# A change to a kernel

A Trainium2 kernel in raw Bass. Each change is traced through the code before it is run; then its result is given, and at the end why.

## The inputs

From the reference program:

~~~python
kernel_name = 'mk_adj_ffn_d4_adj_r2_8b2232'
~~~

The reference program's inputs, by name, type and shape:

~~~text
x: float32 [64, 128, 128]
adj: float32 [64, 128, 128]
L0_gnn_W_rel: float32 [128, 128]
L0_gnn_b_rel: float32 [128]
L0_gnn_W_root: float32 [128, 128]
L0_gnn_ln_gamma: float32 [128]
L0_gnn_ln_beta: float32 [128]
L0_ffn_U_i: float32 [128, 128]
L0_ffn_V_i: float32 [128, 128]
L0_ffn_b_i: float32 [128]
L0_ffn_U_f: float32 [128, 128]
L0_ffn_V_f: float32 [128, 128]
L0_ffn_b_f: float32 [128]
L0_ffn_U_c: float32 [128, 128]
L0_ffn_V_c: float32 [128, 128]
L0_ffn_b_c: float32 [128]
L0_ffn_U_o: float32 [128, 128]
L0_ffn_V_o: float32 [128, 128]
L0_ffn_b_o: float32 [128]
L1_gnn_weight: float32 [256, 128]
L1_gnn_bias: float32 [128]
L1_ffn_Wr: float32 [128, 8]
L1_ffn_br: float32 [8]
L1_ffn_W1: float32 [8, 128, 256]
L1_ffn_b1: float32 [8, 256]
L1_ffn_W2: float32 [8, 256, 128]
L1_ffn_b2: float32 [8, 128]
L1_ffn_gamma: float32 [128]
L1_ffn_beta: float32 [128]
L2_gnn_Wq: float32 [128, 128]
L2_gnn_Wk: float32 [128, 128]
L2_gnn_Wv: float32 [128, 128]
L2_gnn_Wo: float32 [128, 128]
L2_gnn_bo: float32 [128]
L2_ffn_Wr: float32 [128, 8]
L2_ffn_W1s: float32 [128, 512]
L2_ffn_b1s: float32 [512]
L2_ffn_W2s: float32 [512, 128]
L2_ffn_b2s: float32 [128]
L2_ffn_W1p: float32 [8, 128, 512]
L2_ffn_b1p: float32 [8, 512]
L2_ffn_W2p: float32 [8, 512, 128]
L2_ffn_b2p: float32 [8, 128]
L3_gnn_weight: float32 [128, 128]
L3_gnn_bias: float32 [128]
L3_ffn_router_w: float32 [32, 128]
L3_ffn_router_b: float32 [32]
L3_ffn_W1: float32 [32, 128, 32]
L3_ffn_b1: float32 [32, 32]
L3_ffn_W2: float32 [32, 32, 128]
L3_ffn_b2: float32 [32, 128]
~~~

## The kernel

This version passes the check below. Parts that the changes do not touch are left out, as marked.

~~~python
import concourse.bass as bass
from concourse import mybir
from contextlib import ExitStack
FP32 = mybir.dt.float32
INT32 = mybir.dt.int32
UINT32 = mybir.dt.uint32
ALU = mybir.AluOpType
ACT = mybir.ActivationFunctionType
AX = mybir.AxisListType
P = 128
B, T, H = 64, 128, 128
G = 4
NG = B // G
GW = G * T
# ... lines 15 to 20 left out
HD = H // HEADS
HP = 32
HC = P // HP
NC = HEADS // HC
E2, F2 = 8, 512
C2 = F2 // P
E3, F3 = 32, 32
# ... lines 28 to 33 stand in the diff
    depth = max(lag for lag, _ in parts)
    first = depth + 2 + depth % 2
    def one(j):
# ... lines 37 to 39 left out
    for j in range(first):
# ... lines 41 to 47 left out
def in_turn(n, parts):
    depth = max(lag for lag, _ in parts)
    for j in range(n + depth):
        for lag, emit in parts:
            if 0 <= j - lag < n:
                emit(j - lag)
def unrolled(n, parts):
    in_turn(n, [(lag, lambda i, emit=emit: emit(i, i % 2, i // 2)) for lag, emit in parts])
def reused(eng, sem, i, lag, per=1):
    if isinstance(i, int) and i < lag:
        return
    eng.wait_ge(sem, (i - (lag - 1)) * per)
def program(nc, a, out):
    ctx = ExitStack()
    with ctx:
        def sb(name, shape, dt=FP32):
            return ctx.enter_context(nc.sbuf_tensor(name, shape, dt))
# ... lines 65 to 68 left out
        def lb(name, shape, dt=FP32):
            return layers[0].enter_context(nc.sbuf_tensor(name, shape, dt))
# ... lines 71 to 80 left out
        X = sb("X", [P, B * H])
        AT = sb("AT", [P, B * T])
        FEAT = sb("FEAT", [P, B * T])
        AUX = sb("AUX", [P, B * T + B])
        EXP = sb("EXP", [P, 6144])
        BANKS = ctx.enter_context(nc.psum_tensor("BANKS", [P, 8, 512], FP32))
        PS = [BANKS[:, k, :] for k in range(8)]
        ident = sb("ident", [P, P])
        ones = sb("ones", [P, P])
# ... lines 90 to 95 left out
        RS = sb("RS", [P, 2, 5, G])
        STATSB = sb("STATSB", [P, 2, G, 6])
        MVB = sb("MVB", [P, 2, G, 2])
        RSB = sb("RSB", [P, 2, 2, G])
        WA = sb("WA", [P, 2, GW])
        WB = sb("WB", [P, 2, GW])
        WC = sb("WC", [P, 2, GW])
        WD = sb("WD", [P, 2, GW])
        WC2 = sb("WC2", [P, 2, GW])
        WF = sb("WF", [P, 2, GW])
# ... lines 106 to 108 left out
        def cols(t, i, w=GW, at=0, n=None):
            n = w if n is None else n
            return t[:, i * w + at:i * w + at + n] if isinstance(i, int) else t[:, bass.ds(i * w + at, n)]
        def tile(t, k):
            return t[:, k * T:(k + 1) * T]
# ... lines 114 to 143 left out
        def transpose4(pe, ps, src, s_done):
            for k in range(G):
                last = pe.transpose(tile(ps, k), tile(src, k), ident[:])
            last.then_inc(s_done, 1)
        s = setup
        load0 = s.load
        with nc.Block() as block:
            @block.gpsimd
            def _(pool):
# ... lines 153 to 158 left out
                pool.affine_select(out=ident[:], in_=ident[:], compare_op=ALU.not_equal, fill=1.0, base=0,
                                   pattern=[[-1, P]], channel_multiplier=1).then_inc(s.const, 1)
# ... lines 161 to 167 left out
        NMR = sb("NMR", [P, 2, G])
        NEG = sb("NEG", [P, 2, G])
        wr = {}
        for at, gate in enumerate("cio"):
# ... lines 172 to 175 left out
        with nc.Block() as block:
# ... lines 177 to 193 left out
            def _(v):
# ... lines 195 to 197 left out
                def norm(i, par, half):
                    v.wait_ge(s.r2, i + 1)
                    reused(v, s.h_ps, i, 2)
                    for k in range(G):
                        last = v.tensor_scalar(tile(WA[:, par], k), cols(X, i, GW, k * H, H), MV[:, par, k, 0:1],
                                               PWB[:, par, 1, 1, k:k + 1], ALU.subtract, ALU.mult)
                    last.then_inc(s.xn, 1)
# ... lines 205 to 263 left out
                def xT(i, par, half):
                    act.wait_ge(s.x_ps, i + 1)
                    act.copy(FEAT_v[:, G * i:G * i + G, :], PS[5].rearrange("p (b t) -> p b t", b=G)).then_inc(s.xT, 1)
# ... lines 267 to 302 left out
                def xT(i, par, half):
                    pe.wait_ge(s.xn2, i + 1)
                    reused(pe, s.xT, i, 1)
                    transpose4(pe, PS[5], WE[:, par], s.x_ps)
# ... lines 307 to 464 left out
                def xT(i, par, half):
                    act.wait_ge(s.x_ps, i + 1)
                    reused(act, s.agg, i, 2)
                    act.copy(WB[:, par], PS[2]).then_inc(s.xT, 1)
                def norm(i, par, half):
                    act.wait_ge(s.m1, i + 1)
                    reused(act, s.x_ps, i, 2)
                    for k in range(G):
                        last = act.activation(tile(WA[:, par], k), cols(X, i, GW, k * H, H), ACT.Identity,
                                              scale=RS[:, par, 1, k:k + 1], bias=NMR1[:, 0, par, k:k + 1])
                    last.then_inc(s.xn, 1)
# ... lines 476 to 498 left out
                def xT(i, par, half):
                    pe.wait_ge(s.xn, i + 1)
                    reused(pe, s.xT, i, 1)
                    transpose4(pe, PS[2], WA[:, par], s.x_ps)
# ... lines 503 to 724 left out
                def first(i):
                    act.wait_ge(s.y_ps, i + 1)
                    reused(act, s.z, i, 2)
                    act.activation(M1[:, i % 2, 0:H], tile(PS[2 + i % 2], 0), ACT.Copy, scale=WBC[:, 2 * i:2 * i + 1]).then_inc(s.m1, 1)
# ... lines 729 to 742 left out
                def norm(i):
                    v.scalar_tensor_tensor(D1[:, i % 2, 0:H], Z1[:, i % 4, :], MVB[:, i % 2, 0, 0:1], gam[:], ALU.subtract, ALU.mult
                                           ).then_inc(s.n, 1)
# ... lines 746 to 794 left out
                def xT(i, par, half):
                    act.wait_ge(s.x_ps, i + 1)
                    act.copy(cols(FEAT, i), PS[par]).then_inc(s.xT, 1)
# ... lines 798 to 800 left out
                def xT(i, par, half):
                    pe.wait_ge(s.xn, i + 1)
                    reused(pe, s.xT, i, 2)
                    transpose4(pe, PS[par], WA[:, par], s.x_ps)
# ... lines 805 to 810 left out
                def keep_warm(i, par, half):
                    pe.matmul(PS[7].rearrange("p (g h) -> p g h", g=G), ident[:], ident[:].unsqueeze(1).to_broadcast([P, G, H]),
                              start=True, stop=True)
# ... lines 814 to 819 left out
        VP = EXP[:, 4 * SW:4 * SW + 2 * HEADS * HP].rearrange("p (a h d) -> p a h d", a=2, h=HEADS)
# ... lines 821 to 826 left out
        NEGMAX = lb("NEGMAX", [P, 2, HEADS])
# ... lines 828 to 963 left out
        R_SEND = 7
# ... lines 965 to 977 left out
        sent2 = nc.dram_tensor("scratch_sent2", (ROWS2, ROW2), FP32, kind="Internal").ap()
# ... lines 979 to 995 left out
        BT = FEAT[:, 7640:7640 + C2 * NT2].rearrange("p (c t) -> p c t", c=C2)
# ... lines 997 to 1007 left out
        with nc.Block() as block:
# ... lines 1009 to 1076 left out
                def xT(i):
                    pe.wait_ge(s.xn, i + 1)
                    reused(pe, s.xT, i, 1)
                    for k in range(G):
                        last = pe.transpose(tile(PS[0], k), OUTBOX[:, i % R_SEND, 0, k, 0:H], ident[:])
                    last.then_inc(s.x_ps, 1)
# ... lines 1083 to 1126 left out
                def turn(t):
                    pe.wait_ge(s_in[t % R_IN], 16 * (t // R_IN + 1))
                    reused(pe, s.ex2_xT, t, 2)
                    pe.transpose(PS[t % 2][:, 0:P], XI[:, t % R_IN, 0:H], ident[:]).then_inc(s.ex2_t_ps, 1)
# ... lines 1131 to 1151 left out
            def _(act):
                def xT(i):
                    act.wait_ge(s.x_ps, i + 1)
                    reused(act, s.h_ps, i, R_XT, C2)
                    act.copy(XTS[i % R_XT], PS[0]).then_inc(s.xT, 1)
                def twin(i):
                    act.wait_ge(s.xn, i + 1)
                    act.copy(OUTBOX[:, i % R_SEND, 1, :, 0:H], OUTBOX[:, i % R_SEND, 0, :, 0:H]).then_inc(s.twin, 1)
                def gelu(i):
# ... lines 1161 to 1163 left out
                    for c in range(C2):
                        act.wait_ge(s.h_ps, i * C2 + c + 1)
                        act.activation(HSH[:, i % 2, c * GW:(c + 1) * GW], PS[2 + c % 2], ACT.Gelu,
                                       bias=b1_2[:, c:c + 1]).then_inc(s.gelu, 1)
# ... lines 1168 to 1171 left out
                def gelu(t):
                    act.wait_ge(s.ex2_h_ps, t + 1)
                    reused(act, s.ex2_y_ps, t, R_H)
                    for c in range(C2):
                        last = act.activation(tile(HR[:, t % R_H], c), tile(PS[2 + t % 2], c), ACT.Gelu,
                                              bias=BT[:, c, t:t + 1])
                    last.then_inc(s.ex2_gelu, 1)
                def xT(t):
                    act.wait_ge(s.ex2_t_ps, t + 1)
                    reused(act, s.ex2_h_ps, t, 3)
                    act.copy(XTI[:, t % 3, :], PS[t % 2][:, 0:P]).then_inc(s.ex2_xT, 1)
# ... lines 1183 to 1185 left out
            def _(v):
                def stats(i):
                    statistics(v, i, i % 2, STATS, MV, s.raw, s.mv)
                def norm(i):
                    slot, par = i % R_SEND, i % 2
# ... lines 1191 to 1214 left out
                def choice(i):
                    par, ring = i % 2, i % 4
# ... lines 1217 to 1292 left out
                def first(t):
                    e = v.value_load(EOFI[0:1, t:t + 1]).with_bounds(min_val=0, max_val=E2 - 1)
                    reused(v, s.ex2_h_ps, t, R_W)
                    v.tensor_copy(W1R[:, t % R_W, :], W1_2[:, bass.ds(e, 1), :].rearrange("p a f -> p (a f)")).then_inc(s.ex2_w1, 1)
                def result(t):
# ... lines 1298 to 1301 left out
                    v.tensor_tensor(YO[:, t % R_OUT, :], PS[4 + t % 2][:, 0:H],
                                    B2BC[:].rearrange("p e d -> p (e d)")[:, bass.ds(e * H, H)], ALU.add).then_inc(s.ex2_y, 1)
                v.wait_ge(s.ex2_b2, 1)
                for r in range(R_SEND):
                    v.wait_ge(s_sent[r], 2 * G * 16 * len(range(r, NG, R_SEND)))
# ... lines 1307 to 1321 stand in the diff
        w3 = lb("w3", [H, H])
        b3row = lb("b3row", [1, H])
        rw3 = lb("rw3", [H, E3])
        rbrow = lb("rbrow", [1, E3])
        NB3 = lb("NB3", [P, 2, G])
# ... lines 1327 to 1355 stand in the diff
        s_in3 = (s.ex3_in0, s.ex3_in1, s.ex3_in2, s.ex3_in3, s.ex3_in4, s.ex3_in5, s.ex3_in6, s.ex3_in7, s.ex3_in8, s.ex3_in9, s.ex3_in10, s.ex3_in11,
                 s.ex3_in12, s.ex3_in13, s.ex3_in14, s.ex3_in15, s.ex3_in16, s.ex3_in17, s.ex3_in18, s.ex3_in19, s.ex3_in20, s.ex3_in21, s.ex3_in22, s.ex3_in23)
# ... lines 1358 to 1382 stand in the diff
        with nc.Block() as block:
# ... lines 1384 to 1404 stand in the diff
                def dev2(i):
                    inverse_deviation(pool, i, i % 2, MVB, RSB, s.mv2, s.var2, s.rstd2)
                def send(i):
                    pool.wait_ge(s.pos, i + 1)
                    pool.wait_ge(s.twin, i + 1)
                    for k in range(G):
                        b = G * i + k
                        pool.indirect_dma_start(out=sent3, out_offset=bass.IndirectOffsetOnAxis(ap=POS3[:, b:b + 1], axis=0),
                                                in_=OUTBOX3[:, i % R_SEND3, k, :], in_offset=None).then_inc(s_sent3[i % R_SEND3], 16)
                in_turn(NG, [(0, dev), (2, dev2), (6, send)])
                for r in range(R_SEND3):
# ... lines 1416 to 1422 stand in the diff
                    pool.wait_ge(s_out3[k], 4 * 16 * (NQ // RG3))
            @block.sync
            def _(sp):
# ... lines 1426 to 1429 left out
                def fetch(i):
                    reused(sp, s.used, i, 3)
                    for n in range(2):
# ... lines 1433 to 1465 stand in the diff
                def keep_warm(i):
                    pe.matmul(BANKS[:, 7, :].rearrange("p (g h) -> p g h", g=G), ident[:], ident[:].unsqueeze(1).to_broadcast([P, G, H]),
                              start=True, stop=True)
                def keep_warm_late(i):
                    if i < NG - 1:
                        keep_warm(i)
                def xT(i):
                    pe.wait_ge(s.xn, i + 1)
                    reused(pe, s.xT, i, 1)
                    transpose4(pe, PS[0], WA[:, i % 2], s.x_ps)
# ... lines 1476 to 1497 left out
                def logits(i):
                    pe.wait_ge(s.f, i + 1)
                    reused(pe, s.idx, i, 1)
                    pe.matmul(PS[5][:, 0:G * E3].rearrange("p (g e) -> p g e", g=G), ones[0:1, :],
                              rbrow[:].unsqueeze(1).to_broadcast([1, G, E3]), start=True, stop=False, skip_group_check=True)
                    for k in range(G):
                        last = pe.matmul(PS[5][:, k * E3:(k + 1) * E3], tile(WF[:, i % 2], k), rw3[:],
                                         start=False, stop=(k == G - 1), skip_group_check=True)
                    last.then_inc(s.lg_ps, 1)
                def rank(i):
                    pe.wait_ge(s.hot, i + 1)
# ... lines 1509 to 1522 stand in the diff
                pe.wait_ge(s.ctab, 2)
# ... lines 1524 to 1572 stand in the diff
                    act.wait_ge(s.shift1, i + 1)
                    reused(act, s.x_ps, i, 2)
                    for k in range(G):
                        last = act.activation(tile(WA[:, i % 2], k), cols(X, G * i + k, H), ACT.Identity,
                                              scale=RS[:, i % 2, 1, k:k + 1], bias=NB3[:, i % 2, k:k + 1])
                    last.then_inc(s.xn, 1)
                def xT(i):
                    act.wait_ge(s.x_ps, i + 1)
                    reused(act, s.sw_ps, i, 2)
                    act.copy(WB[:, i % 2], PS[0]).then_inc(s.xT, 1)
                def support(i):
                    act.wait_ge(s.sw_ps, i + 1)
                    reused(act, s.conv, i, 2)
                    act.copy(WC2[:, i % 2], PS[1]).then_inc(s.sw, 1)
                def norm2(i):
                    slot, par = i % R_SEND3, i % 2
                    act.wait_ge(s.nb, i + 1)
# ... lines 1590 to 1624 stand in the diff
                    v.wait_ge(s_got[i % 3], 2 * 16 * (i // 3 + 1))
                    for n in range(2):
                        for k in range(G):
                            b = G * i + k
                            x = cols(X, b, H)
                            last = v.scalar_tensor_tensor(x, GOT[:, i % 3, n, k * H:(k + 1) * H], GATES[:, n, b:b + 1], x,
                                                          ALU.mult, ALU.add)
                        last.then_inc((s.half, s.used)[n], 1)
# ... lines 1633 to 1635 left out
                def shift1(i):
                    v.wait_ge(s.rstd, i + 1)
                    reused(v, s.xn, i, 2)
                    v.scalar_tensor_tensor(NB3[:, i % 2, :], MV[:, i % 2, :, 0], -1.0, RS[:, i % 2, 1, :], ALU.mult, ALU.mult
                                           ).then_inc(s.shift1, 1)
                def add(i):
                    v.wait_ge(s.conv, i + 1)
                    v.scalar_tensor_tensor(cols(X, i), PS[2 + i % 2], 0.0, cols(X, i), ALU.max, ALU.add).then_inc(s.x1, 1)
                    wait_apart(v, s.x1, i + 1)
                    statistics(v, i, i % 2, STATSB, MVB, s.raw2, s.mv2)
                def shift(i):
                    slot, par = i % R_SEND3, i % 2
# ... lines 1648 to 1656 stand in the diff
                    v.wait_ge(s.lg_ps, i + 1)
                    for k in range(G):
                        last = v.max(TOP3[:, par, k, :], PS[5][:, k * E3:(k + 1) * E3])
                    last.then_inc(s.top, 1)
                    wait_apart(v, s.top, i + 1)
                    for k in range(G):
                        last = v.max_index(IDX3[:, par, k, :], TOP3[:, par, k, :], PS[5][:, k * E3:(k + 1) * E3])
                    last.then_inc(s.idx, 1)
# ... lines 1665 to 1680 stand in the diff
                    v.wait_ge(s.pp, i + 1)
                    v.reduce_sum(PF3[:, i % 2, :], PP3[:], AX.X).then_inc(s.pf, 1)
                    v.wait_ge(s.pf, i + 1)
                    v.tensor_copy(POS3[:, G * i:G * i + G], PF3[:, i % 2, :]).then_inc(s.pos, 1)
                v.wait_ge(s.w, 4 * 16)
                v.tensor_scalar(dw[:], w3[:], SPARSITY, None, ALU.is_gt).then_inc(s.posw, 1)
                v.tensor_scalar(dwn[:], w3[:], -SPARSITY, None, ALU.is_lt).then_inc(s.neg, 1)
                v.wait_ge(s.neg, 1)
                v.wait_ge(s.posw, 1)
                v.tensor_tensor(w3[:], dw[:], dwn[:], ALU.subtract).then_inc(s.dw, 1)
                v.wait_ge(s.dw, 1)
                v.tensor_scalar(dw[:], w3[:], SPARSITY, None, ALU.mult).then_inc(s.dws, 1)
                v.wait_ge(s.g1, 1)
                v.wait_ge(s.ctab, 3)
# ... lines 1695 to 1712 stand in the diff
                v.wait_ge(s.ex3_ge, 1)
                v.reduce_sum(TOE3, LE3, AX.X).then_inc(s.ex3_sel, 1)
# ... lines 1715 to 1725 stand in the diff
                v.scalar_tensor_tensor(ROWF3, TOE3, float(CAP3), DD3, ALU.mult, ALU.add).then_inc(s.ex3_row, 1)
# ... lines 1727 to 1755 stand in the diff
    import numpy as np
    import concourse.bacc as bacc
# ... lines 1758 to 1775 left out
~~~

## The check

Each version is built for the chip and then run in the instruction-level simulator with its race detector on. The run must end, and the outputs must be finite and agree with the reference within bounds. A version can fail by a data race, a semaphore race, a deadlock, NaN or inf, wrong values, a read of memory that it has not written, or a refusal by the build. The simulator fills memory that was never written with NaN and refuses most reads of bytes that still belong to an earlier tile.

## Change 1, to the kernel above

~~~diff
--- before.py
+++ after.py
@@ -28,6 +28,7 @@
 C3 = E3 * F3 // P
 EC3 = E3 // C3
 SPARSITY = 0.01
+NEVER = -2.0 ** 100
 CAPACITY = float(-(-B * T * 5 // (4 * E1)))
 STEPS = 8
 def pipelined(eng, n, parts):
@@ -1307,15 +1308,16 @@
                 in_turn(NT2, [(0, first), (3, result)])
         layer()
         s = sems("l3", "w raw mv var rstd xn x_ps xT sw_ps sw conv x1 raw2 mv2 var2 rstd2 nb xn2 ids twin f_ps f lg_ps lg top "
-                 "idx idf hot ms car rk rb pp pf pos neg posw dw dws g1 ctab got0 got1 got2 half used blank shift1 sent0 "
-                 "sent1 sent2 sent3 sent4 sent5 sent6 "
+                 "idx part hot ms car rk rb pp pf pos neg posw dw dws g1 ctab got0 got1 got2 half used blank shift1 sent0 "
+                 "sent1 sent2 sent3 sent4 sent5 sent6 none "
                  "ex3_tot ex3_ai ex3_bi ex3_nt ex3_b0 ex3_tri ex3_cu ex3_zr ex3_blank ex3_ge ex3_sel ex3_prp ex3_prv "
-                 "ex3_ex ex3_dd ex3_row ex3_oh ex3_flip ex3_oneh ex3_tab ex3_bb ex3_bt ex3_xn ex3_t_ps ex3_xT ex3_h_ps "
+                 "ex3_ex ex3_dd ex3_row ex3_flip ex3_tab ex3_xn ex3_t_ps ex3_xT ex3_hot ex3_h_ps "
                  "ex3_hT ex3_y_ps ex3_y ex3_in0 ex3_in1 ex3_in2 ex3_in3 ex3_in4 ex3_in5 ex3_in6 ex3_in7 "
                  "ex3_in8 ex3_in9 ex3_in10 ex3_in11 ex3_in12 ex3_in13 ex3_in14 ex3_in15 ex3_in16 ex3_in17 ex3_in18 "
                  "ex3_in19 ex3_in20 ex3_in21 ex3_in22 ex3_in23 ex3_out0 ex3_out1 ex3_out2 ex3_out3 ex3_out4 ex3_out5 "
-                 "ex3_w2 ex3_w1 ex3_w2c")
+                 "ex3_w")
         s_got = (s.got0, s.got1, s.got2)
+        L3, M3 = E3 // 4, 4
         GOT = EXP[:, 0:3 * 2 * GW].rearrange("p (a n k) -> p a n k", a=3, n=2)
         dw = lb("dw", [H, H])
         dwn = lb("dwn", [H, H])
@@ -1327,29 +1329,29 @@
         iota32 = lb("iota32", [P, E3])
         TOP3 = lb("TOP3", [P, 2, G, 8])
         IDX3 = lb("IDX3", [P, 2, G, 8], UINT32)
-        HOT = lb("HOT", [P, 4, G, E3])
-        CAR3 = lb("CAR3", [P, 4, E3])
-        MS3 = lb("MS3", [P, E3])
-        RB3 = lb("RB3", [P, G, E3])
-        PP3 = lb("PP3", [P, G, E3])
+        PART3 = lb("PART3", [P, 2, 2, G], INT32)
+        HOT = lb("HOT", [P, 4, G, L3])
+        CAR3 = lb("CAR3", [P, 4, L3])
+        MS3 = lb("MS3", [P, L3])
+        RB3 = lb("RB3", [P, G, L3])
+        PP3 = lb("PP3", [P, G, L3])
         PF3 = lb("PF3", [P, 2, G])
-        EBASE3 = lb("EBASE3", [P, G, E3])
+        EBASE3 = lb("EBASE3", [P, G, L3])
         UPPER3 = lb("UPPER3", [P, P])
         POS3 = lb("POS3", [P, B], INT32)
         IDS3 = lb("IDS3", [P, B], INT32)
-        b1_3 = lb("b1_3", [E3, F3])
         CAP3 = B * T + P
-        ROWS3 = E3 * CAP3 + E3 * P
-        ROW3 = H + 3
-        NONE3 = lb("NONE3", [P, H + 2 + 2 * E3])
+        ROWS3 = L3 * CAP3 + L3 * P
+        AT_X, AT_R = M3, M3 + H
+        ROW3 = AT_R + 3
+        NONE3 = lb("NONE3", [P, AT_R + 2 + 2 * L3])
         sent3 = nc.dram_tensor("scratch_sent3", (ROWS3, ROW3), FP32, kind="Internal").ap()
         R_SEND3 = 7
         s_sent3 = (s.sent0, s.sent1, s.sent2, s.sent3, s.sent4, s.sent5, s.sent6)
         OUTBOX3 = FEAT[:, 0:R_SEND3 * G * ROW3].rearrange("p (a k w) -> p a k w", a=R_SEND3, k=G)
         OUTBOX3_I = FEAT[:, 0:R_SEND3 * G * ROW3].bitcast(INT32).rearrange("p (a k w) -> p a k w", a=R_SEND3, k=G)
-        W1_3 = EXP[:, 3072:3072 + E3 * F3]
         load_e3 = ctx.enter_context(nc.semaphore("load_e3"))
-        NT3 = B * T // P + E3
+        NT3 = B * T // P + L3
         NQ = NT3 // 4
         out_rows = out.rearrange("b t h -> (b t) h")
         R3, RG3 = 24, 6
@@ -1358,25 +1360,27 @@
         s_out3 = (s.ex3_out0, s.ex3_out1, s.ex3_out2, s.ex3_out3, s.ex3_out4, s.ex3_out5)
         XI3 = FEAT[:, 0:R3 * ROW3].rearrange("p (a n) -> p a n", a=R3)
         XI3_I = FEAT[:, 0:R3 * ROW3].bitcast(INT32).rearrange("p (a n) -> p a n", a=R3)
-        XN3 = FEAT[:, 3200:3200 + 4 * H].rearrange("p (a n) -> p a n", a=4)
-        XT3 = FEAT[:, 3712:3712 + 4 * P].rearrange("p (a n) -> p a n", a=4)
-        HT3 = FEAT[:, 4480:4480 + 2 * P].rearrange("p (a n) -> p a n", a=2)
-        YO3 = FEAT[:, 4736:4736 + R3 * H].rearrange("p (a n) -> p a n", a=R3)
-        W1C3 = FEAT[:, 4224:4224 + 4 * F3].rearrange("p (a n) -> p a n", a=4)
-        W2R3, B2R3 = AUX[0:F3, 0:E3 * H], AUX[0:1, E3 * H:2 * E3 * H]
-        W2C3 = EXP[:, 0:3 * H].rearrange("p (a n) -> p a n", a=3)
-        B2C3 = EXP[:, 3 * H:6 * H].rearrange("p (a n) -> p a n", a=3)
-        ONEH3 = EXP[0:E3, 4900:4900 + NT3]
-        BT3 = EXP[:, 5000:5000 + NQ]
-        LE3, PRP3, OHT3 = (EXP[:, 4200 + 40 * k:4200 + 40 * k + E3] for k in range(3))
+        Y3, OB3 = (PS[4], PS[5]), (PS[6], PS[7])
+        XN3 = FEAT[:, 3840:3840 + 2 * GW].rearrange("p (a n) -> p a n", a=2)
+        YO3 = FEAT[:, 4864:4864 + R3 * H].rearrange("p (a n) -> p a n", a=R3)
+        XT3 = EXP[:, 0:2 * GW].rearrange("p (a n) -> p a n", a=2)
+        HT3 = EXP[:, 1024:1024 + 2 * GW].rearrange("p (a n) -> p a n", a=2)
+        OT3 = EXP[:, 2048:2048 + 2 * P].rearrange("p (a n) -> p a n", a=2)
+        OP3 = EXP[:, 3072:3072 + 2 * P].rearrange("p (a n) -> p a n", a=2)
+        WT3 = AUX[:, 0:L3 * 256]
+        BT3 = AUX[:, L3 * 256:2 * L3 * 256]
+        BT3_G = BT3.rearrange("p (g n) -> p g n", g=L3)
+        WR3 = [w[:].rearrange("p a n -> p (a n)") for w in (WA, WB, WF)]
+        BR3 = WC2[:].rearrange("p a n -> p (a n)")[:, 0:3 * 256].rearrange("p (a n) -> p a n", a=3)
+        LE3, PRP3 = (EXP[:, 4200 + 40 * k:4200 + 40 * k + L3] for k in range(2))
         TOE3, PREV3, EOF3, DD3, ROWF3 = (EXP[:, 4400 + 4 * k:4400 + 4 * k + 1] for k in range(5))
-        TRI3 = WC[:].rearrange("p a n -> p (a n)").rearrange("p (e f) -> p e f", e=E3)
-        CUP3 = WD[:].rearrange("p a n -> p (a n)").rearrange("p (e f) -> p e f", e=E3)
-        ZROW3 = lb("ZROW3", [P, E3], INT32)
-        AI3 = lb("AI3", [P, E3], INT32)
-        BI3 = lb("BI3", [P, E3], INT32)
-        NTF3 = lb("NTF3", [P, E3])
-        CUM3 = lb("CUM3", [P, E3])
+        TRI3 = lb("TRI3", [P, L3, L3])
+        CUP3 = lb("CUP3", [P, L3, L3])
+        ZROW3 = lb("ZROW3", [P, L3], INT32)
+        AI3 = lb("AI3", [P, L3], INT32)
+        BI3 = lb("BI3", [P, L3], INT32)
+        NTF3 = lb("NTF3", [P, L3])
+        CUM3 = lb("CUM3", [P, L3])
         PIDX3 = lb("PIDX3", [P, 1])
         EOFI3 = lb("EOFI3", [1, NT3], INT32)
         ROWI3 = lb("ROWI3", [1, NT3], INT32)
@@ -1384,21 +1388,23 @@
             @block.gpsimd
             def _(pool):
                 pool.iota(PIDX3[:], [[0, 1]], base=0, channel_multiplier=1, allow_small_or_imprecise_dtypes=True)
-                pool.memset(TRI3, 1.0).then_inc(s.ex3_b0, 1)
+                pool.memset(TRI3[:], 1.0).then_inc(s.ex3_b0, 1)
                 pool.wait_ge(s.ex3_b0, 1)
-                pool.affine_select(out=TRI3, in_=TRI3, compare_op=ALU.is_ge, fill=0.0, base=0,
-                                   pattern=[[1, E3], [-1, E3]], channel_multiplier=0).then_inc(s.ex3_tri, 1)
+                pool.affine_select(out=TRI3[:], in_=TRI3[:], compare_op=ALU.is_ge, fill=0.0, base=0,
+                                   pattern=[[1, L3], [-1, L3]], channel_multiplier=0).then_inc(s.ex3_tri, 1)
                 pool.iota(iota32[:], [[1, E3]], base=0, channel_multiplier=0, allow_small_or_imprecise_dtypes=True
                           ).then_inc(s.g1, 1)
-                pool.iota(EBASE3[:], [[0, G], [CAP3, E3]], base=0, channel_multiplier=0, allow_small_or_imprecise_dtypes=True)
+                pool.iota(EBASE3[:], [[0, G], [CAP3, L3]], base=0, channel_multiplier=0, allow_small_or_imprecise_dtypes=True)
                 pool.iota(IDS3[:], [[T, B]], base=0, channel_multiplier=1)
                 pool.memset(NONE3[:], 0.0).then_inc(s.blank, 1)
                 pool.memset(CAR3[:, 0, :], 0.0).then_inc(s.ctab, 1)
                 pool.affine_select(out=UPPER3[:], in_=ones[:], compare_op=ALU.is_gt, fill=0.0, base=0,
                                    pattern=[[1, P]], channel_multiplier=-1).then_inc(s.ctab, 1)
                 pool.wait_ge(s.blank, 1)
-                pool.iota(NONE3[:, H + 2:H + 2 + 2 * E3].bitcast(INT32), [[P, 2 * E3]], base=B * T, channel_multiplier=1
+                pool.iota(NONE3[:, AT_R + 2:AT_R + 2 + 2 * L3].bitcast(INT32), [[P, 2 * L3]], base=B * T, channel_multiplier=1
                           ).then_inc(s.ctab, 1)
+                pool.memset(BT3, NEVER).then_inc(s.none, 1)
+                pool.memset(OP3, 0.0).then_inc(s.none, 1)
                 def dev(i):
                     reused(pool, s.xn, i, 2)
                     inverse_deviation(pool, i, i % 2, MV, RS, s.mv, s.var, s.rstd)
@@ -1416,7 +1422,7 @@
                     pool.wait_ge(s_sent3[r], G * 16 * len(range(r, NG, R_SEND3)))
                 def send(t):
                     pool.wait_ge(s.ex3_y, t // 4 + 1)
-                    pool.indirect_dma_start(out=out_rows, out_offset=bass.IndirectOffsetOnAxis(ap=XI3_I[:, t % R3, H + 2:ROW3], axis=0),
+                    pool.indirect_dma_start(out=out_rows, out_offset=bass.IndirectOffsetOnAxis(ap=XI3_I[:, t % R3, AT_R + 2:ROW3], axis=0),
                                             in_=YO3[:, t % R3, :], in_offset=None, bounds_check=B * T - 1, oob_is_err=False).then_inc(s_out3[t // 4 % RG3], 16)
                 in_turn(NT3, [(0, send)])
                 for k in range(RG3):
@@ -1433,33 +1439,40 @@
                         rows = made2[n * B * T + i * GW:n * B * T + (i + 1) * GW, :].rearrange("(k p) h -> p k h", k=G)
                         sp.dma_start(GOT[:, i % 3, n, :].rearrange("p (k h) -> p k h", k=G), rows).then_inc(s_got[i % 3], 16)
                 def later(i):
+                    if i < L3:
+                        some = slice(M3 * i, M3 * i + M3)
+                        sp.dma_start(WT3[:, 256 * i:256 * i + P].rearrange("p (e f) -> p e f", e=M3),
+                                     a["L3_ffn_W1"][some].rearrange("e d f -> d e f")).then_inc(load_e3, 16)
+                        sp.dma_start(WT3[:, 256 * i + P:256 * i + 2 * P], a["L3_ffn_W2"][some].rearrange("e f d -> (e f) d")
+                                     ).then_inc(load_e3, 16)
                     if i == 0:
-                        sp.dma_start(b1_3[:], a["L3_ffn_b1"]).then_inc(load_e3, 16)
-                        sp.dma_start(W1_3.rearrange("p (e f) -> p e f", e=E3), a["L3_ffn_W1"].rearrange("e d f -> d e f")
-                                     ).then_inc(load_e3, 16)
                         sp.wait_ge(s.ctab, 3)
-                    if i >= 1 and i < 9:
-                        for k in range(4 * (i - 1), 4 * i):
-                            sp.dma_start(sent3[E3 * CAP3 + k * P:E3 * CAP3 + (k + 1) * P, :], NONE3[:, E3 + k:E3 + k + ROW3]
-                                         ).then_inc(s.blank, 16)
-                    if i == 9:
-                        sp.dma_start(W2R3.rearrange("p (e d) -> p e d", e=E3), a["L3_ffn_W2"].rearrange("e f d -> f e d")).then_inc(s.ex3_w2, 16)
-                        sp.dma_start(B2R3, a["L3_ffn_b2"].rearrange("(o e) d -> o (e d)", o=1)).then_inc(s.ex3_w2, 16)
+                        sp.wait_ge(s.none, 2)
+                    if i >= 1 and i < 1 + L3:
+                        k = i - 1
+                        sp.dma_start(sent3[L3 * CAP3 + k * P:L3 * CAP3 + (k + 1) * P, :], NONE3[:, L3 + k:L3 + k + ROW3]
+                                     ).then_inc(s.blank, 16)
+                    if i >= 9 and i < 9 + 4:
+                        j = 32 * (i - 9)
+                        for e in range(M3):
+                            sp.dma_start(BT3_G[j + e:j + e + 1, :, F3 * e:F3 * e + F3],
+                                         a["L3_ffn_b1"].rearrange("(g e) f -> e g f", e=M3)[e:e + 1]).then_inc(load_e3, 16)
+                        sp.dma_start(BT3_G[j:j + M3, :, P:2 * P], a["L3_ffn_b2"].rearrange("(g e) d -> e g d", e=M3)).then_inc(load_e3, 16)
                 in_turn(NG, [(0, fetch), (2, later)])
-                sp.wait_ge(s.blank, 1 + E3 * 16)
+                sp.wait_ge(s.blank, 1 + L3 * 16)
                 def load(t):
                     r = sp.value_load(ROWI3[0:1, t:t + 1]).with_bounds(min_val=0, max_val=ROWS3 - P)
                     if t >= R3:
                         sp.wait_ge(s_out3[t // 4 % RG3], 4 * 16 * (t // R3))
                     sp.dma_start(XI3[:, t % R3, :], sent3[bass.ds(r, P), :]).then_inc(s_in3[t % R3], 16)
                 sp.wait_ge(s.ex3_zr, 1)
-                for e in range(0, E3 // 2):
+                for e in range(0, L3 // 2):
                     r = sp.value_load(ZROW3[0:1, e:e + 1]).with_bounds(min_val=0, max_val=ROWS3 - P)
                     sp.dma_start(sent3[bass.ds(r, P), :], NONE3[:, e:e + ROW3]).then_inc(s.ex3_blank, 16)
                 sp.wait_ge(s.ex3_tab, 2)
                 for r in range(R_SEND3):
                     sp.wait_ge(s_sent3[r], G * 16 * len(range(r, NG, R_SEND3)))
-                sp.wait_ge(s.ex3_blank, E3 * 16)
+                sp.wait_ge(s.ex3_blank, L3 * 16)
                 in_turn(NT3, [(0, load)])
             @block.tensor
             def _(pe):
@@ -1509,14 +1522,14 @@
                     if i:
                         pe.wait_ge(s.car, i)
                         pe.wait_ge(s.rb, i)
-                    dst = PS[6][:, 0:G * E3]
+                    dst = PS[6][:, 0:G * L3]
                     pe.matmul(dst, UPPER3[:], HOT[:, i % 4].rearrange("p g e -> p (g e)"), start=True, stop=False, skip_group_check=True)
                     for k in range(G - 1):
-                        rest = HOT[:, i % 4, k, :].unsqueeze(1).to_broadcast([P, G - 1 - k, E3])
-                        pe.matmul(PS[6][:, (k + 1) * E3:G * E3].rearrange("p (g e) -> p g e", e=E3), ones[:], rest,
+                        rest = HOT[:, i % 4, k, :].unsqueeze(1).to_broadcast([P, G - 1 - k, L3])
+                        pe.matmul(PS[6][:, (k + 1) * L3:G * L3].rearrange("p (g e) -> p g e", e=L3), ones[:], rest,
                                   start=False, stop=False, skip_group_check=True)
-                    before = CAR3[:, i % 4, :].unsqueeze(1).to_broadcast([P, G, E3])
-                    pe.matmul(dst.rearrange("p (g e) -> p g e", e=E3), ones[:], before,
+                    before = CAR3[:, i % 4, :].unsqueeze(1).to_broadcast([P, G, L3])
+                    pe.matmul(dst.rearrange("p (g e) -> p g e", e=L3), ones[:], before,
                               start=False, stop=True, skip_group_check=True).then_inc(s.rk, 1)
                 pe.wait_ge(s.w, 4 * 16)
                 pe.wait_ge(s.dws, 1)
@@ -1524,49 +1537,45 @@
                 def totals(i):
                     if i == NG - 1:
                         pe.wait_ge(s.car, NG)
-                        pe.matmul(PS[7][:, 0:E3], ones[:], CAR3[:, NG % 4, :], start=True, stop=True).then_inc(s.ex3_tot, 1)
+                        pe.matmul(PS[7][:, 0:L3], ones[:], CAR3[:, NG % 4, :], start=True, stop=True).then_inc(s.ex3_tot, 1)
                 in_turn(NG, [(2, conv), (0, keep_warm), (4, logits), (1, xT), (0, keep_warm), (3, feat), (1, support), (6, keep_warm_late),
                              (5, totals), (5, rank), (0, keep_warm)])
-                pe.wait_ge(load_e3, 2 * 16)
-                pe.wait_ge(s.ex3_oh, 1)
-                pe.transpose(PS[5][0:E3, 0:NT3], OHT3[0:NT3, :], ident[0:NT3, 0:NT3])
+                pe.wait_ge(s.ex3_ex, 1)
                 pe.transpose(PS[5][0:1, 128:128 + NT3], EOF3[0:NT3, :], ident[0:NT3, 0:NT3])
                 pe.wait_ge(s.ex3_row, 1)
                 pe.transpose(PS[5][0:1, 256:256 + NT3], ROWF3[0:NT3, :], ident[0:NT3, 0:NT3]).then_inc(s.ex3_flip, 1)
-                pe.wait_ge(s.ex3_oneh, 1)
-                for j in range(4):
-                    last = pe.matmul(PS[6][F3 * j:F3 * (j + 1), 0:NQ], b1_3[:],
-                                     ONEH3.rearrange("p (q j) -> p j q", j=4)[:, j, :], start=True, stop=True)
-                last.then_inc(s.ex3_bb, 1)
-                def turn(t):
-                    pe.wait_ge(s.ex3_xn, t + 1)
-                    reused(pe, s.ex3_xT, t, 2)
-                    pe.transpose(PS[t % 2][:, 0:P], XN3[:, t % 4, :], ident[:]).then_inc(s.ex3_t_ps, 1)
-                def keep_warm(t):
-                    pe.matmul(PS[3][:, 0:2 * P], ident[:], W1_3[:, 0:2 * P], start=True, stop=True)
-                def up(t):
-                    q, j = t // 4, t % 4
-                    pe.wait_ge(s.ex3_w1, t + 1)
-                    pe.wait_ge(s.ex3_xT, t + 1)
-                    if j == 0:
-                        reused(pe, s.ex3_hT, q, 1)
-                    pe.matmul(PS[2][F3 * j:F3 * (j + 1), 0:P], W1C3[:, t % 4, :], XT3[:, t % 4, :],
-                              start=True, stop=True).then_inc(s.ex3_h_ps, 1)
-                def down(t):
-                    q = t // 4
-                    if t % 4 == 3:
-                        reused(pe, s.ex3_y, q, 1)
-                        pe.wait_ge(s.ex3_hT, q + 1)
-                        pe.wait_ge(s.ex3_w2c, 8 * (q + 1))
-                        for j in range(4):
-                            dst = tile(PS[4 + j], 0)
-                            rows, row = slice(F3 * j, F3 * (j + 1)), slice(F3 * j, F3 * j + 1)
-                            pe.matmul(dst, ones[row, :], B2C3[row, q % 3, :], start=True, stop=False)
-                            last = pe.matmul(dst, HT3[rows, q % 2, :], W2C3[rows, q % 3, :], start=False, stop=True)
-                        last.then_inc(s.ex3_y_ps, 1)
-                pe.wait_ge(s.ex3_tab, 2)
-                pe.wait_ge(s.ex3_bt, 1)
-                in_turn(NT3, [(0, turn), (0, keep_warm), (1, up), (2, down)])
+                def turn(q):
+                    reused(pe, s.ex3_hot, q, 2)
+                    pe.wait_ge(s.ex3_xn, q + 1)
+                    pe.transpose(OB3[q % 2][:, 0:P], OP3[:, q % 2, :], ident[:])
+                    reused(pe, s.ex3_xT, q, 2)
+                    transpose4(pe, PS[q % 2], XN3[:, q % 2], s.ex3_t_ps)
+                def mask(q):
+                    pe.wait_ge(s.ex3_hot, q + 1)
+                    pe.wait_ge(s.ex3_w, 8 * (q + 1))
+                    reused(pe, s.ex3_hT, q, 2)
+                    reused(pe, s.ex3_y, q, 2)
+                    for j in range(4):
+                        rows = slice(32 * j, 32 * j + M3)
+                        pe.matmul(tile(PS[2 + q % 2], j), BR3[rows, q % 3, 0:P], OT3[rows, q % 2, :],
+                                  start=True, stop=False, skip_group_check=True)
+                    for j in range(4):
+                        rows = slice(32 * j, 32 * j + M3)
+                        pe.matmul(tile(Y3[q % 2], j), OT3[rows, q % 2, :], BR3[rows, q % 3, P:2 * P],
+                                  start=True, stop=False, skip_group_check=True)
+                def up(q):
+                    pe.wait_ge(s.ex3_xT, q + 1)
+                    for j in range(4):
+                        last = pe.matmul(tile(PS[2 + q % 2], j), WR3[q % 3][:, 256 * j:256 * j + P], tile(XT3[:, q % 2], j),
+                                         start=False, stop=True, skip_group_check=True)
+                    last.then_inc(s.ex3_h_ps, 1)
+                def down(q):
+                    pe.wait_ge(s.ex3_hT, q + 1)
+                    for j in range(4):
+                        last = pe.matmul(tile(Y3[q % 2], j), tile(HT3[:, q % 2], j), WR3[q % 3][:, 256 * j + P:256 * j + 2 * P],
+                                         start=False, stop=True, skip_group_check=True)
+                    last.then_inc(s.ex3_y_ps, 1)
+                in_turn(NQ, [(0, turn), (1, mask), (1, up), (2, down)])
             @block.scalar
             def _(act):
                 def norm(i):
@@ -1590,35 +1599,32 @@
                     reused(act, s.f_ps, i, 2)
                     for k in range(G):
                         last = act.activation(tile(WE[:, par], k), cols(X, G * i + k, H), ACT.Identity,
-                                              scale=OUTBOX3[:, slot, k, H:H + 1], bias=OUTBOX3[:, slot, k, H + 1:H + 2])
+                                              scale=OUTBOX3[:, slot, k, AT_R:AT_R + 1], bias=OUTBOX3[:, slot, k, AT_R + 1:AT_R + 2])
                     last.then_inc(s.xn2, 1)
-                    act.copy(OUTBOX3[:, slot, :, 0:H], cols(X, i).rearrange("p (k h) -> p k h", k=G)).then_inc(s.twin, 1)
+                    act.copy(OUTBOX3[:, slot, :, AT_X:AT_R], cols(X, i).rearrange("p (k h) -> p k h", k=G)).then_inc(s.twin, 1)
                 def feat(i):
                     act.wait_ge(s.f_ps, i + 1)
                     reused(act, s.lg_ps, i, 2)
                     act.copy(WF[:, i % 2], PS[4]).then_inc(s.f, 1)
                 in_turn(NG, [(1, norm), (1, xT), (3, norm2), (3, feat), (1, support)])
-                def first(t):
-                    e = act.value_load(EOFI3[0:1, t:t + 1]).with_bounds(min_val=0, max_val=E3 - 1)
-                    reused(act, s.ex3_h_ps, t, 4)
-                    act.copy(W1C3[:, t % 4, :], W1_3[:, bass.ds(e * F3, F3)]).then_inc(s.ex3_w1, 1)
-                    q, j = t // 4, t % 4
+                def first(q):
                     reused(act, s.ex3_y_ps, q, 3)
-                    act.copy(W2C3[F3 * j:F3 * (j + 1), q % 3, :], W2R3[:, bass.ds(e * H, H)]).then_inc(s.ex3_w2c, 1)
-                    act.copy(B2C3[F3 * j:F3 * j + 1, q % 3, :], B2R3[:, bass.ds(e * H, H)]).then_inc(s.ex3_w2c, 1)
-                def units(t):
-                    q = t // 4
-                    if t % 4 == 3:
-                        act.wait_ge(s.ex3_h_ps, t + 1)
-                        reused(act, s.ex3_y_ps, q, 2)
-                        act.activation(HT3[:, q % 2, :], PS[2][:, 0:P], ACT.Relu, bias=BT3[:, q:q + 1]).then_inc(s.ex3_hT, 1)
+                    for j in range(4):
+                        e = act.value_load(EOFI3[0:1, 4 * q + j:4 * q + j + 1]).with_bounds(min_val=0, max_val=L3 - 1)
+                        rows = slice(32 * j, 32 * j + M3)
+                        act.copy(BR3[rows, q % 3, :], BT3[rows, bass.ds(e * 256, 256)]).then_inc(s.ex3_w, 1)
+                        act.copy(WR3[q % 3][:, 256 * j:256 * j + 256], WT3[:, bass.ds(e * 256, 256)]).then_inc(s.ex3_w, 1)
+                def units(q):
+                    act.wait_ge(s.ex3_h_ps, q + 1)
+                    reused(act, s.ex3_y_ps, q, 2)
+                    act.activation(HT3[:, q % 2, :], PS[2 + q % 2], ACT.Relu).then_inc(s.ex3_hT, 1)
                 act.wait_ge(s.ex3_zr, 1)
-                for e in range(E3 // 2, E3):
+                for e in range(L3 // 2, L3):
                     r = act.value_load(ZROW3[0:1, e:e + 1]).with_bounds(min_val=0, max_val=ROWS3 - P)
                     act.dma_start(sent3[bass.ds(r, P), :], NONE3[:, e:e + ROW3]).then_inc(s.ex3_blank, 16)
-                act.wait_ge(s.ex3_bt, 1)
-                act.wait_ge(s.ex3_w2, 2 * 16)
-                in_turn(NT3, [(0, first), (2, units)])
+                act.wait_ge(load_e3, (2 * L3 + 4 * (M3 + 1)) * 16)
+                act.wait_ge(s.ex3_tab, 2)
+                in_turn(NQ, [(2, units), (0, first)])
             @block.vector
             def _(v):
                 def combine(i):
@@ -1648,9 +1654,9 @@
                     v.wait_ge(s.rstd2, i + 1)
                     if i >= R_SEND3:
                         v.wait_ge(s_sent3[slot], G * 16 * (i // R_SEND3))
-                    v.tensor_copy(OUTBOX3_I[:, slot, :, H + 2], IDS3[:, G * i:G * i + G]).then_inc(s.ids, 1)
-                    v.tensor_copy(OUTBOX3[:, slot, :, H], RSB[:, par, 1, :])
-                    v.scalar_tensor_tensor(OUTBOX3[:, slot, :, H + 1], MVB[:, par, :, 0], -1.0, RSB[:, par, 1, :], ALU.mult, ALU.mult
+                    v.tensor_copy(OUTBOX3_I[:, slot, :, AT_R + 2], IDS3[:, G * i:G * i + G]).then_inc(s.ids, 1)
+                    v.tensor_copy(OUTBOX3[:, slot, :, AT_R], RSB[:, par, 1, :])
+                    v.scalar_tensor_tensor(OUTBOX3[:, slot, :, AT_R + 1], MVB[:, par, :, 0], -1.0, RSB[:, par, 1, :], ALU.mult, ALU.mult
                                            ).then_inc(s.nb, 1)
                 def top(i):
                     par = i % 2
@@ -1665,16 +1671,22 @@
                 def choice(i):
                     par, ring = i % 2, i % 4
                     v.wait_ge(s.idx, i + 1)
+                    v.tensor_scalar(PART3[:, par, 0, :], IDX3[:].bitcast(INT32)[:, par, :, 0], 2, None, ALU.arith_shift_right)
+                    v.tensor_scalar(PART3[:, par, 1, :], IDX3[:].bitcast(INT32)[:, par, :, 0], M3 - 1, None, ALU.bitwise_and
+                                    ).then_inc(s.part, 1)
                     reused(v, s.rk, i, 3)
-                    v.tensor_tensor(HOT[:, ring], iota32[:].unsqueeze(1).to_broadcast([P, G, E3]),
-                                    IDX3[:, par, :, 0].unsqueeze(2).to_broadcast([P, G, E3]), ALU.is_equal).then_inc(s.hot, 1)
+                    v.wait_ge(s.part, i + 1)
+                    v.tensor_tensor(HOT[:, ring], iota32[:, 0:L3].unsqueeze(1).to_broadcast([P, G, L3]),
+                                    PART3[:, par, 0, :].unsqueeze(2).to_broadcast([P, G, L3]), ALU.is_equal).then_inc(s.hot, 1)
+                    v.tensor_tensor(OUTBOX3[:, i % R_SEND3, :, 0:M3], iota32[:, 0:M3].unsqueeze(1).to_broadcast([P, G, M3]),
+                                    PART3[:, par, 1, :].unsqueeze(2).to_broadcast([P, G, M3]), ALU.is_equal)
                     v.wait_ge(s.hot, i + 1)
                     v.reduce_sum(MS3[:], HOT[:, ring].rearrange("p g e -> p e g"), AX.X).then_inc(s.ms, 1)
                     v.wait_ge(s.ms, i + 1)
                     v.tensor_tensor(CAR3[:, (i + 1) % 4, :], CAR3[:, ring, :], MS3[:], ALU.add).then_inc(s.car, 1)
                 def place(i):
                     v.wait_ge(s.rk, i + 1)
-                    v.tensor_tensor(RB3[:].rearrange("p g e -> p (g e)"), PS[6][:, 0:G * E3],
+                    v.tensor_tensor(RB3[:].rearrange("p g e -> p (g e)"), PS[6][:, 0:G * L3],
                                     EBASE3[:].rearrange("p g e -> p (g e)"), ALU.add).then_inc(s.rb, 1)
                     v.wait_ge(s.rb, i + 1)
                     v.tensor_tensor(PP3[:], HOT[:, i % 4], RB3[:], ALU.mult).then_inc(s.pp, 1)
@@ -1695,18 +1707,18 @@
                 def ends(i):
                     if i == NG - 1:
                         v.wait_ge(s.ex3_tot, 1)
-                        v.tensor_tensor(ZROW3[:], PS[7][:, 0:E3], EBASE3[:, 0, :], ALU.add).then_inc(s.ex3_zr, 1)
+                        v.tensor_tensor(ZROW3[:], PS[7][:, 0:L3], EBASE3[:, 0, :], ALU.add).then_inc(s.ex3_zr, 1)
                 in_turn(NG, [(1, shift1), (0, combine), (0, stats), (5, choice), (3, shift), (2, add), (4, top), (6, ends), (6, place)])
-                v.tensor_scalar(AI3[:], PS[7][:, 0:E3], float(P - 1), None, ALU.add).then_inc(s.ex3_ai, 1)
+                v.tensor_scalar(AI3[:], PS[7][:, 0:L3], float(P - 1), None, ALU.add).then_inc(s.ex3_ai, 1)
                 v.wait_ge(s.ex3_ai, 1)
                 v.tensor_scalar(BI3[:], AI3[:], 7, None, ALU.arith_shift_right).then_inc(s.ex3_bi, 1)
                 v.wait_ge(s.ex3_bi, 1)
                 v.tensor_copy(NTF3[:], BI3[:]).then_inc(s.ex3_nt, 1)
                 v.wait_ge(s.ex3_nt, 1)
                 v.wait_ge(s.ex3_tri, 1)
-                v.tensor_tensor(CUP3, TRI3, NTF3[:].unsqueeze(1).to_broadcast([P, E3, E3]), ALU.mult).then_inc(s.ex3_cu, 1)
+                v.tensor_tensor(CUP3[:], TRI3[:], NTF3[:].unsqueeze(1).to_broadcast([P, L3, L3]), ALU.mult).then_inc(s.ex3_cu, 1)
                 v.wait_ge(s.ex3_cu, 1)
-                v.reduce_sum(CUM3[:], CUP3, AX.X).then_inc(s.ex3_cu, 1)
+                v.reduce_sum(CUM3[:], CUP3[:], AX.X).then_inc(s.ex3_cu, 1)
                 v.wait_ge(s.ex3_cu, 2)
                 v.tensor_scalar(LE3, CUM3[:], PIDX3[:, 0:1], None, ALU.is_le).then_inc(s.ex3_ge, 1)
                 v.scalar_tensor_tensor(PRP3, CUM3[:], PIDX3[:, 0:1], NTF3[:], ALU.is_le, ALU.mult).then_inc(s.ex3_prp, 1)
@@ -1715,11 +1727,9 @@
                 v.wait_ge(s.ex3_prp, 1)
                 v.reduce_sum(PREV3, PRP3, AX.X).then_inc(s.ex3_prv, 1)
                 v.wait_ge(s.ex3_sel, 1)
-                v.tensor_scalar(EOF3, TOE3, float(E3 - 1), None, ALU.min).then_inc(s.ex3_ex, 1)
+                v.tensor_scalar(EOF3, TOE3, float(L3 - 1), None, ALU.min).then_inc(s.ex3_ex, 1)
                 v.wait_ge(s.ex3_prv, 1)
                 v.tensor_tensor(DD3, PIDX3[:], PREV3, ALU.subtract).then_inc(s.ex3_dd, 1)
-                v.wait_ge(s.ex3_ex, 1)
-                v.tensor_scalar(OHT3, iota32[:], EOF3, None, ALU.is_equal).then_inc(s.ex3_oh, 1)
                 v.wait_ge(s.ex3_dd, 1)
                 v.tensor_scalar(DD3, DD3, float(P), None, ALU.mult).then_inc(s.ex3_dd, 1)
                 v.wait_ge(s.ex3_dd, 2)
@@ -1727,29 +1737,29 @@
                 v.wait_ge(s.ex3_flip, 1)
                 v.tensor_copy(ROWI3[:], PS[5][0:1, 256:256 + NT3]).then_inc(s.ex3_tab, 1)
                 v.tensor_copy(EOFI3[:], PS[5][0:1, 128:128 + NT3]).then_inc(s.ex3_tab, 1)
-                v.tensor_copy(ONEH3, PS[5][0:E3, 0:NT3]).then_inc(s.ex3_oneh, 1)
-                v.wait_ge(s.ex3_bb, 1)
-                v.tensor_copy(BT3, PS[6][:, 0:NQ]).then_inc(s.ex3_bt, 1)
-                def norm(t):
-                    v.wait_ge(s_in3[t % R3], 16 * (t // R3 + 1))
-                    reused(v, s.ex3_t_ps, t, 4)
-                    v.tensor_scalar(XN3[:, t % 4, :], XI3[:, t % R3, 0:H], XI3[:, t % R3, H:H + 1],
-                                    XI3[:, t % R3, H + 1:H + 2], ALU.mult, ALU.add).then_inc(s.ex3_xn, 1)
-                def xT(t):
-                    v.wait_ge(s.ex3_t_ps, t + 1)
-                    reused(v, s.ex3_h_ps, t, 4)
-                    v.tensor_copy(XT3[:, t % 4, :], PS[t % 2][:, 0:P]).then_inc(s.ex3_xT, 1)
-                def result(t):
-                    q = t // 4
-                    if t % 4 == 3:
-                        v.wait_ge(s.ex3_y_ps, q + 1)
-                        if q >= RG3:
-                            v.wait_ge(s_out3[q % RG3], 4 * 16 * (q // RG3))
-                        at = (4 * q) % R3
-                        made = BANKS[:, 4:8, 0:H]
-                        v.scalar_tensor_tensor(YO3[:, at:at + 4, :], made, 0.0, XI3[:, at:at + 4, 0:H], ALU.max, ALU.add).then_inc(s.ex3_y, 1)
-                v.wait_ge(s.ex3_bt, 1)
-                in_turn(NT3, [(0, norm), (1, xT), (3, result)])
+                def norm(q):
+                    reused(v, s.ex3_t_ps, q, 2)
+                    for j in range(4):
+                        t = 4 * q + j
+                        v.wait_ge(s_in3[t % R3], 16 * (t // R3 + 1))
+                        v.tensor_scalar(tile(XN3[:, q % 2], j), XI3[:, t % R3, AT_X:AT_R], XI3[:, t % R3, AT_R:AT_R + 1],
+                                               XI3[:, t % R3, AT_R + 1:AT_R + 2], ALU.mult, ALU.add)
+                    at = 4 * q % R3
+                    v.tensor_copy(OP3[:, q % 2, :].rearrange("p (k c) -> p k c", k=4)[:, :, 0:M3], XI3[:, at:at + 4, 0:M3]).then_inc(s.ex3_xn, 1)
+                def xT(q):
+                    v.wait_ge(s.ex3_t_ps, q + 1)
+                    reused(v, s.ex3_h_ps, q, 2)
+                    v.tensor_copy(OT3[:, q % 2, :], OB3[q % 2][:, 0:P]).then_inc(s.ex3_hot, 1)
+                    v.tensor_copy(XT3[:, q % 2, :], PS[q % 2]).then_inc(s.ex3_xT, 1)
+                def result(q):
+                    v.wait_ge(s.ex3_y_ps, q + 1)
+                    if q >= RG3:
+                        v.wait_ge(s_out3[q % RG3], 4 * 16 * (q // RG3))
+                    at = (4 * q) % R3
+                    made = Y3[q % 2].rearrange("p (k h) -> p k h", k=4)
+                    v.scalar_tensor_tensor(YO3[:, at:at + 4, :], made, 0.0, XI3[:, at:at + 4, AT_X:AT_R], ALU.max, ALU.add).then_inc(s.ex3_y, 1)
+                v.wait_ge(s.none, 2)
+                in_turn(NQ, [(4, result), (2, xT), (0, norm)])
         release()
         layer()
 def kernel(**inputs):
~~~

### Trace

**Step 1. The hunks in order.**
- Constants: adds `NEVER = -2.0 ** 100`.
- Semaphores: adds `part`, `none`, `ex3_hot`, `ex3_w`. Drops `ex3_oh`, `ex3_oneh`, `ex3_bb`, `ex3_bt`, `ex3_w1`, `ex3_w2`, `ex3_w2c`, `idf`. `L3=8` groups of `M3=4` experts.
- Buffers: `HOT`, `CAR3`, `RB3` and others shrink to 8 columns. `PART3` is new. `ROW3` becomes 135, `NT3` 72, `NQ` 18. FEAT, EXP and AUX are carved again.
- gpsimd: `TRI3` is its own tensor; memsets of `BT3` and `OP3`; the id column moves to `AT_R + 2`.
- sync: grouped weights go to `WT3`, biases to `BT3`, fewer blanks.
- tensor: `rank` and `totals` are narrower; the tail becomes `turn`, `mask`, `up`, `down` per quad, in banks 0 to 7.
- scalar: `first` copies `WR3`/`BR3`; `units` is one Relu.
- vector: `choice` splits the index; the tail `norm`, `xT`, `result` runs per quad.

**Step 2. Do the carved regions fit?** `OUTBOX3` takes 7·4·135 = 3780 columns of FEAT, `XI3` 3240, `XN3` 3840 to 4864, `YO3` 4864 to 7936, of 8192. In EXP, `XT3`, `HT3` and `OT3` end at 2304, `OP3` is 3072 to 3328, and the small tables start at 4200. `WT3` and `BT3` end at 4096 of AUX's 8256. `WR3` needs 4·256 = 1024 columns, the size of `WA`; `BR3` needs 768 of `WC2`. No overlap among live pieces is printed.

**Step 3. Are the padding rows sound?** `NONE3` is 150 wide. The largest slice is `NONE3[:, L3+k:L3+k+ROW3]` with k=7, columns 15 to 150. Its columns 0 to 3 fall in the zeroed part, so padding tokens have an all-zero one-hot. Ids sit at slice column 134, values from 8192 up, dropped by `bounds_check`. With at least 64 used tiles, at most 8 of 72 are spare, matching the 8 blank blocks.

**Step 4. Index split.** The two integer `tensor_scalar` ops write `PART3`, the second incrementing `s.part`; `v.wait_ge(s.part, i + 1)` precedes the comparisons. The one-hot write into `OUTBOX3[:, i % R_SEND3, :, 0:M3]` at lag 5 follows `shift(i)` at lag 3, which waited for the slot's earlier sends. `send` waits `s.pos`, incremented by a later Vector instruction of `place`. That closes it.

**Step 5. Loads.** `load_e3` is awaited at (16 + 4·5)·16 = 576. `later` issues 2 DMAs for i=0..7 and 5 for i=9..12: 16 + 20 = 36 DMAs, 576. The `BT3` memset precedes its DMAs by `sp.wait_ge(s.none, 2)` in `later(0)`. Source and destination shapes agree: [1,8,32] for b1, [4,8,128] for b2.

**Step 6. Can the new tail deadlock?** Tensor order: turn(0), turn(1), mask(0), up(0), turn(2), mask(1), up(1), down(0), turn(3), mask(2). Mask(0) needs `ex3_hot` 1, given by xT(0) in Vector trip 2, which needs only turn(0), and `ex3_w` 8, from first(0). Mask(2) needs `ex3_y` 1: result(0) in Vector trip 4 needs down(0), already issued, which needs units(0) in Scalar trip 2. Xn for turn(3) comes in trip 3, after `t_ps` 2. A middle trip repeats this shifted by one. At the end, down(17) and result(17) drain with 18/6 = 3 rounds per `s_out3`. No cycle appears.

**Step 7. Reuse in the tail.** `WR3[0]` overwrites `WA`; Scalar waits `ex3_tab` 2, which follows `ex3_flip`, after all earlier Tensor reads. `WR3[q % 3]` reuse waits `ex3_y_ps`. `OP3[q % 2]` reuse waits `ex3_t_ps`. Bank 5 is first overwritten by mask(1), ordered after Vector's table copies through `ex3_hot`. These hold.

**Step 8. Does the mask survive until `up` adds to it?** The deciding lines in `mask`:
`pe.matmul(tile(PS[2 + q % 2], j), BR3[rows, q % 3, 0:P], OT3[rows, q % 2, :], start=True, stop=False, skip_group_check=True)`
run for j=0,1,2,3, and only then does `up` issue `start=False` onto the same tiles. All four tiles are 128 columns of one 2 KiB bank on all 128 partitions.

The Trainium skill's PSUM page states that a first-in-group matmul clears the written bits of the whole bank on the quadrants it writes, not only of its own columns. For q=0 in bank 2: j=0 sets bits of columns 0 to 127; j=1 clears the whole bank and sets 128 to 255; j=2 clears again; j=3 leaves only 384 to 511 set. The data stays.

Then `up(0)` j=0 finds clear bits and overwrites: the bias and NEVER values are gone. The same happens for j=1 and j=2; only j=3 accumulates. `skip_group_check=True` disables the check by name, and the page says the chip raises no error.

**Step 9. Effect on values.** For j=0..2, PS[2] holds x·W1 of all four experts with no bias and no −2^100. Relu keeps positive hidden units of three wrong experts as well, and W2 of all four is summed. `Y3` repeats the pattern: `mask` opens four groups in bank 4 or 5, and `down` overwrites j=0..2, losing b2 there. About three of every four tiles get a sum over four experts. Everything is finite: no NEVER remains there, and in j=3 Relu turns it into 0.

**Step 10. A second defect in the same lines.** `rows = slice(32 * j, 32 * j + M3)` puts the four mask matmuls on different row tiles, back to back in one bank with no wait. The TensorE and PSUM rules say different row tiles may not write one bank at once, and software must order them. The replaced `down` gave each row tile its own bank, `PS[4 + j]`. Whether the race detector follows overlap inside one engine's queue is not settled by the printed lines.

**Step 11. Other operands.** `result` reads one PSUM tensor and one SBUF tensor, and `units` has one PSUM input: legal. K=4 operands start at 0, 32, 64, 96 on both sides.

**Step 12. Weighing.** Step 8 holds on every schedule: three quarters of the masks and biases are dropped, giving finite wrong sums. Step 10 could be reported as a bank conflict if row tiles within one queue are modelled, so it ranks second. The forecast is a run that ends with values far from the reference.

Verdict before the run: it gives wrong values (chance of passing: 10 in 100).

### Result

The version failed with a data race.

~~~text
PsumBankConflict: PSUM bank conflict (core 0): PE WRITE(BANKS) and the earlier PE WRITE(BANKS) both use PSUM bank 2, partitions 0-31, and nothing orders them: the earlier instruction is PE instruction #6935 and engine PE is only synchronized with PE instructions through #6929. PSUM collision: two Tensor Engine matmuls from different row tiles (stationary operands at SBUF partitions 0 and 32, tiling mode 32x128) write the same PSUM bank quadrant (partitions 0-127 and 0-127) without ordering. The PE array runs different row tiles of one tiling mode concurrently; on trn2 this is NRT error 1004 (PSUM_COLLISION) at 4 or more fp32 columns per matmul and silently wrong sums at 1-2 columns.
Prior Instruction I-35560 :  PE Matmult wait:S[l3_ex3_w]>=8 out=[dt.float32@BANKS_set+1024:[[4096, 128], [1, 128]]] in=[dt.float32@EXP_set+2048:[[6144, 4], [1, 128]], dt.float32@WC2_set:[[1024, 4], [1, 128]]] start_tensor_calc=True stop_tensor_calc=False tile_size=(32, 128) tile_position=(0, 0) 
Current Instruction I-35561 :  PE Matmult out=[dt.float32@BANKS_set+1152:[[4096, 128], [1, 128]]] in=[dt.float32@EXP_set+198656:[[6144, 4], [1, 128]], dt.float32@WC2_set+32768:[[1024, 4], [1, 128]]] start_tensor_calc=True stop_tensor_calc=False tile_size=(32, 128) tile_position=(32, 0) 
~~~

## Trying a fix

Step 10 found it: I-35560 and I-35561 are `mask`'s j=0 and j=1, row tiles (0, 0) and (32, 0), both in bank 2, with PE synchronized only through #6929. The `Y3` loop repeats this. Each j needs a completion wait, and Step 8's repeated `start=True` must go.

~~~diff
--- before.py
+++ after.py
@@ -1316,5 +1316,5 @@
                  "ex3_in8 ex3_in9 ex3_in10 ex3_in11 ex3_in12 ex3_in13 ex3_in14 ex3_in15 ex3_in16 ex3_in17 ex3_in18 "
                  "ex3_in19 ex3_in20 ex3_in21 ex3_in22 ex3_in23 ex3_out0 ex3_out1 ex3_out2 ex3_out3 ex3_out4 ex3_out5 "
-                 "ex3_w")
+                 "ex3_w ex3_row_tile")
         s_got = (s.got0, s.got1, s.got2)
         L3, M3 = E3 // 4, 4
@@ -1558,10 +1558,10 @@
                     for j in range(4):
                         rows = slice(32 * j, 32 * j + M3)
+                        if j:
+                            pe.wait_ge(s.ex3_row_tile, 4 * q + j)
                         pe.matmul(tile(PS[2 + q % 2], j), BR3[rows, q % 3, 0:P], OT3[rows, q % 2, :],
-                                  start=True, stop=False, skip_group_check=True)
-                    for j in range(4):
-                        rows = slice(32 * j, 32 * j + M3)
+                                  start=(j == 0), stop=False, skip_group_check=True)
                         pe.matmul(tile(Y3[q % 2], j), OT3[rows, q % 2, :], BR3[rows, q % 3, P:2 * P],
-                                  start=True, stop=False, skip_group_check=True)
+                                  start=(j == 0), stop=False, skip_group_check=True).then_inc(s.ex3_row_tile, 1)
                 def up(q):
                     pe.wait_ge(s.ex3_xT, q + 1)
~~~

Each j writes two different banks from one row tile, and the next j waits for `4 * q + j` completions, so no two row tiles meet in a bank. One `start=True` per bank clears all four tiles; later ones overwrite clear columns, and `up` and `down` add. The counter has one producer, used in order, and fewer semaphores stand than before the change. The risk is a value or ordering fault elsewhere in the new tail. Chance of passing: 77 in 100.

The patched version passed the check.

The pass confirms that completion waits between the row tiles clear the conflict in both loops; the patched version was not run on a chip. It cures the fault. Only j=1, 2 and 3 need the new wait: j=0 of the next quad writes the other bank of each pair, and a return to the same bank already waits through `reused(pe, s.ex3_hT, q, 2)` and `reused(pe, s.ex3_y, q, 2)`. `start=(j == 0)` also removes step 8's repeated clearing, though no run tested that hunk alone. The four row tiles of `mask` give up their overlap, and one shared count also holds each `PS` matmul behind the previous `Y3` one. No printed line shows another place to mend.

## Why change 1 failed

The deciding rule is on the PSUM page of the Trainium skill and in the message: different row tiles of one tiling mode may not write the same 32-partition quadrant of one bank at the same time, and software must order them. Here every matmul writes all 128 partitions. Queue order alone does not do that.

Before the change, each j of `down` had a bank of its own through `dst = tile(PS[4 + j], 0)`.

The fault is real on a chip: page and message give error 1004 at 4 or more fp32 columns, and here there are 128.

The trace in hindsight. Step 10 reached the real cause, and step 12 ranked it second, because of the doubt in step 10: "Whether the race detector follows overlap inside one engine's queue is not settled by the printed lines". That doubt was treated as a reason to demote. The stated check includes the race detector, and the PSUM page says outright that two TensorE writes from different row tiles into one bank collide. The conflict stands at the first `mask(0)`, before any output can be compared, so it had to rank above wrong values.

Step 8's bit clearing does follow from the PSUM page: each `start=True` clears the written bits of the whole bank on the quadrants it writes. The failing run stopped before any values were compared, so no run shows the wrong sums that step 9 forecast. The patched version removes that fault too, with `start=(j == 0)` in both banks.

The recounted numbers hold: 576 for `load_e3`, 150 columns in `NONE3`, and the trip order of step 6.

To carry over. When a change puts the contraction rows of matmuls on different row tiles, as with starts at partitions 0, 32, 64 and 96, check that no two of those row tiles in one tiling mode write the same quadrant of one PSUM bank without a completion wait or an explicit drain between them, and rank such a pair above faults that only show in the values.
